# Graph network with several kinds of edge messages, 12500 nodes, 412500 edges

A Trainium2 kernel in raw Bass, and a series of changes to it. Each change is traced through the code, then its result is given.

The kernel runs a graph network as a chain of `phase` blocks, each with its own semaphores, which are cleared and followed by an all-engine barrier when the block ends. An edge pass walks 101 turns (`TURNS`) of two halves. In each half SP loads indices and attributes, the Pool gathers 16 columns of table rows into `got`, and the PE builds weight matrices or one-hot products in PSUM. The DVE forms the messages and either sums them by a segmented scan that SP stores, or in `edge_pass_scatter` prepares them for accumulation in PSUM. The loaded and gathered buffers exist once per half, and counting semaphores with thresholds taken from the turn index `i` order their reuse across engines.

## The inputs

The reference program's inputs, by name, type and shape:

~~~text
x: float32 [12500, 16]
src: int32 [412500]
dst: int32 [412500]
edge_attr_16: float32 [412500, 16]
edge_attr_6: float32 [412500, 6]
edge_attr_8: float32 [412500, 8]
edge_type_90: int32 [412500]
edge_weight: float32 [412500]
node_vec1: float32 [12500, 1]
L0_gnn_weight: float32 [16]
L0_gnn_self_loop_weight: float32 []
L1_gnn_W_msg_tp: float32 [16, 8, 16]
L1_gnn_W_msg_lin: float32 [16, 16]
L1_gnn_W_upd_tp: float32 [16, 16, 16]
L1_gnn_W_upd_lin: float32 [16, 16]
L2_gnn_Ws: float32 [16, 16]
L2_gnn_Wa: float32 [1, 48]
L2_gnn_weight: float32 [30, 16, 16]
L2_gnn_w_comp: float32 [90, 30]
L3_gnn_kW1: float32 [6, 128]
L3_gnn_kb1: float32 [128]
L3_gnn_kW2: float32 [128, 128]
L3_gnn_kb2: float32 [128]
L3_gnn_kW3: float32 [128, 256]
L3_gnn_kb3: float32 [256]
L3_gnn_root_W: float32 [4, 16, 16]
L3_gnn_root_b: float32 [4, 16]
~~~

## The kernel

This version passes the check below. Parts that the changes do not touch are left out, as marked.

~~~python
from contextlib import ExitStack, contextmanager
import numpy as np
import concourse.bass as bass
from concourse import mybir
F32 = mybir.dt.float32
I32 = mybir.dt.int32
BF16 = mybir.dt.bfloat16
F16 = mybir.dt.float16
ALU = mybir.AluOpType
ACT = mybir.ActivationFunctionType
AX = mybir.AxisListType.X
P = 128
N = 12500
E = 412500
D = 16
NQ = -(-N // P)
NP_ = P * NQ
C = 16
G = 4
GROUPS = C // G
HALVES = 2
T = -(-E // (P * C * HALVES)) * C * HALVES
EP = P * T
TURNS = T // (C * HALVES)
DD = D * D
CE = C * P
GE = G * P
RELS = 90
BASES = 30
KDIM = 128
EDIM = 6
EDGE8 = 8
DEPTH = 4
LN_EPS = 1e-5
OWNERS = P // D
RANGE = NP_ // OWNERS
BANK = 4
RCOLS = RANGE // BANK
BLOCKS = -(-NQ // 8)
class Chain:
    def __init__(self, eng, sem, base=0):
        self.eng, self.sem, self.base, self.n = eng, sem, base, 0
    def step(self, ins):
        ins.then_inc(self.sem, 1)
        self.n += 1
        self.eng.wait_ge(self.sem, self.base + self.n)
def unique(nc, name):
    return f"{name}_{nc.next_id()}"
@contextmanager
def phase(nc, *names):
    sems = [nc.alloc_semaphore(unique(nc, n)) for n in names]
    with nc.Block() as block:
        yield (block, *sems)
    nc.clear_and_free_semaphores(sems)
    nc.all_engine_barrier()
def blockwise(b):
    places = min(8, NQ - 8 * b)
    return b * 128, places, places * D
def bcast(ap, axis, n):
    v = ap.unsqueeze(axis)
    return v.broadcast_to([n if k == axis else s for k, s in enumerate(v.shape)])
def build(nc, a, out):
    with ExitStack() as ctx:
        def sb(name, shape, dt=F32, where=ctx):
            return where.enter_context(nc.sbuf_tensor(unique(nc, name), shape, dt))
        def ps(name, shape, where, dt=F32):
            return where.enter_context(nc.psum_tensor(unique(nc, name), shape, dt))
        def dram(name, shape, dt=F32):
            return nc.dram_tensor(name, shape, dt).ap()
# ... lines 70 to 114 left out
        SB = dict(locals())
# ... lines 116 to 142 left out
def constants(nc, a, SB):
# ... lines 144 to 167 left out
    with ExitStack() as ctx:
        ii = ctx.enter_context(nc.sbuf_tensor(unique(nc, "iota_i32"), [P, RANGE], I32))
        with phase(nc, "zeroed", "loaded", "iota_made", "dve_step") as (block, zeroed, loaded, iota_made, dve_step):
            @block.gpsimd
            def _(pool):
                pool.iota(ii[:, :], pattern=[[1, RANGE]], base=0, channel_multiplier=0).then_inc(iota_made, 1)
                pool.wait_ge(dve_step, 3)
                pool.iota(ii[:, 0:1], pattern=[[0, 1]], base=0, channel_multiplier=1).then_inc(iota_made, 1)
            @block.sync
            def _(sp):
                for dst, src in loads:
                    sp.dma_start(dst, src).then_inc(loaded, 16)
                sp.wait_ge(zeroed, 5)
                for dst, src in blocks:
                    sp.dma_start(dst, src).then_inc(loaded, 16)
                for sums, w in ((g("sums16"), D), (g("sums32"), 2 * D)):
                    sp.dma_start(sums[EP:EP + P, :], g("rows")[:, 0:w]).then_inc(loaded, 16)
                sp.wait_ge(loaded, 16 * (len(loads) + len(blocks) + 2))
# ... lines 186 to 214 left out
def destinations(nc, a, SB):
    cont, contz, joins = SB["cont"], SB["contz"], SB["joins"]
    with ExitStack() as ctx:
        ti = ctx.enter_context(nc.sbuf_tensor(unique(nc, "ends_i32"), [P, T], I32))
        si = ctx.enter_context(nc.sbuf_tensor(unique(nc, "starts_i32"), [P, T], I32))
        tf = ctx.enter_context(nc.sbuf_tensor(unique(nc, "ends_f32"), [P, T], F32))
        small = ctx.enter_context(nc.sbuf_tensor(unique(nc, "ends_small"), [P, 4], F32))
        diag = ctx.enter_context(nc.sbuf_tensor(unique(nc, "first_diag"), [P, P], F32))
        ones = ctx.enter_context(nc.sbuf_tensor(unique(nc, "first_ones"), [P, P], F32))
        first_row = ctx.enter_context(nc.psum_tensor(unique(nc, "first_row"), [P, P], F32))
        with phase(nc, "loaded", "loaded_src", "diag_made", "row_made", "dve_step") as (
                block, loaded, loaded_src, diag_made, row_made, dve_step):
            @block.sync
            def _(sp):
                sp.dma_start(ti[:, :], a["dst"]).then_inc(loaded, 16)
                sp.dma_start(si[:, :], a["src"]).then_inc(loaded_src, 16)
            @block.tensor
            def _(pe):
                pe.wait_ge(diag_made, 1)
                pe.matmul(first_row[:, :], ones[:, :], diag[:, :], start=True, stop=True).then_inc(row_made, 1)
            @block.vector
            def _(dve):
# ... lines 237 to 260 left out
def relation_weights(nc, a, SB):
    with ExitStack() as ctx:
        basis = ctx.enter_context(nc.sbuf_tensor(unique(nc, "basis"), [BASES, D, D], F32))
        comp = ctx.enter_context(nc.sbuf_tensor(unique(nc, "comp"), [BASES, RELS], F32))
        made = ctx.enter_context(nc.sbuf_tensor(unique(nc, "rel_made"), [RELS, D, D], F32))
        back = ctx.enter_context(nc.sbuf_tensor(unique(nc, "rel_back"), [RELS, D, D], F32))
        ws = ctx.enter_context(nc.sbuf_tensor(unique(nc, "ws"), [D, D], F32))
        wa = ctx.enter_context(nc.sbuf_tensor(unique(nc, "wa"), [D, 3], F32))
        war = ctx.enter_context(nc.sbuf_tensor(unique(nc, "wa_rep"), [D, 3, P], F32))
        p_rel = ctx.enter_context(nc.psum_tensor(unique(nc, "p_rel"), [RELS, DD], F32))
        p_vec = ctx.enter_context(nc.psum_tensor(unique(nc, "p_vec"), [P, 3 * D], F32))
        with phase(nc, "loaded", "rep_made", "pe_done", "copied", "stored", "reloaded", "dve_step") as (
                block, loaded, rep_made, pe_done, copied, stored, reloaded, dve_step):
            @block.sync
            def _(sp):
                sp.dma_start(basis[:, :, :], a["rel_basis"]).then_inc(loaded, 16)
                sp.dma_start(comp[:, :], a["rel_comp"]).then_inc(loaded, 16)
                sp.dma_start(ws[:, :], a["L2_gnn_Ws"]).then_inc(loaded, 16)
                sp.dma_start(wa[:, :], a["wa_cols"]).then_inc(loaded, 16)
                sp.wait_ge(copied, 1)
                sp.dma_start(SB["rel_flat"].rearrange("(i r o) -> r i o", i=D, r=RELS), made[:, :, :]).then_inc(stored, 16)
                sp.wait_ge(stored, 16)
                sp.dma_start(back[:, :, :], SB["rel_flat"].rearrange("(r i o) -> r i o", r=RELS, i=D)).then_inc(reloaded, 16)
            @block.tensor
            def _(pe):
                pe.wait_ge(loaded, 64)
                pe.wait_ge(rep_made, 1)
                pe.matmul(p_rel[:, :], comp[:, :], basis[:, :, :].rearrange("b i o -> b (i o)"), start=True, stop=True)
                for k in range(3):
                    mm = pe.matmul(p_vec[:, k * D:(k + 1) * D], war[:, k, :], ws[:, :], start=True, stop=True)
                mm.then_inc(pe_done, 1)
            @block.vector
            def _(dve):
                dve.wait_ge(loaded, 64)
                dve.tensor_copy(war[:, :, :], bcast(wa[:, :], 2, P)).then_inc(rep_made, 1)
                dve.wait_ge(pe_done, 1)
                dve.tensor_copy(made[:, :, :].rearrange("r i o -> r (i o)"), p_rel[:, :]).then_inc(copied, 1)
                dve.tensor_copy(SB["wvec"][:, :], p_vec[:, :])
                dve.wait_ge(reloaded, 16)
                dve.tensor_copy(SB["wrel"][:, :].rearrange("r (o i) -> r i o", i=D), back[:, :, :]).then_inc(dve_step, 1)
def layernorm(nc, SB):
    x3, h3, tmp3, stat = SB["x3"], SB["h3"], SB["tmp3"], SB["stat"]
# ... lines 303 to 305 left out
        def _(dve):
            c = Chain(dve, dve_step)
            c.step(dve.tensor_reduce(mean, x3, AX, ALU.add))
            c.step(dve.tensor_scalar(mean, mean, 1.0 / D, None, ALU.mult))
            c.step(dve.tensor_tensor(tmp3, x3, bcast(mean, 2, D), ALU.subtract))
            c.step(dve.tensor_tensor(h3, tmp3, tmp3, ALU.mult))
            c.step(dve.tensor_reduce(var, h3, AX, ALU.add))
            dve.tensor_scalar(var, var, 1.0 / D, LN_EPS, ALU.mult, ALU.add).then_inc(var_made, 1)
            dve.wait_ge(root_made, 1)
            c.step(dve.reciprocal(inv, root))
            c.step(dve.tensor_tensor(tmp3, tmp3, bcast(inv, 2, D), ALU.mult))
            c.step(dve.tensor_scalar(h3, tmp3, 0.0, None, ALU.max))
        @block.scalar
        def _(act):
            act.wait_ge(var_made, 1)
            act.activation(root, var, ACT.Sqrt).then_inc(root_made, 1)
def store_table(nc, rows, table):
    with phase(nc, "stored") as (block, stored):
        @block.sync
        def _(sp):
            sp.dma_start(table.rearrange("(p q) f -> p (q f)", p=P), rows[:, :]).then_inc(stored, 16)
            sp.wait_ge(stored, 16)
def gather_chunk(pool, dst, width, table, idx, done):
    for j in range(C):
        pool.indirect_dma_start(
            out=dst[:, j * width:(j + 1) * width], out_offset=None, in_=table,
            in_offset=bass.IndirectOffsetOnAxis(ap=idx[:, j:j + 1], axis=0)).then_inc(done, 16)
def edge_pass(nc, a, SB, kind, table):
    W = 16 if kind == "weighted" else 32
    F = 32 if kind == "relational" else 16
    sums = SB["sums32"] if F == 32 else SB["sums16"]
    sums_v = sums[0:EP, :].rearrange("(p t) f -> p (t f)", p=P)
    cont, contz = SB["cont"], SB["contz"]
    tail = SB["agg"]
    with ExitStack() as ctx:
        def sb(name, shape, dt=F32):
            return ctx.enter_context(nc.sbuf_tensor(unique(nc, name), shape, dt))
        def ps(name, shape):
            return ctx.enter_context(nc.psum_tensor(unique(nc, name), shape, F32))
# ... lines 345 to 372 left out
            hp = sb("hp", [P, C], F32)
            hq = sb("hq", [P, C], F32)
            hk = sb("hk", [P, C], F32)
            ht = sb("ht", [P, C], F32)
            hti = sb("hti", [P, C], I32)
            ohp = sb("ohp", [P, HALVES, C, P], BF16)
            ohq = sb("ohq", [P, HALVES, C, NQ], BF16)
        names = ["idx_in0", "idx_in1", "attr_in0", "attr_in1", "got_in0", "got_in1", "got_used0", "got_used1",
                 "attr_used0", "attr_used1", "w_made", "w_used", "h1_made", "h1_ready", "h2_made", "h2_ready",
                 "hot_made", "hot_used", "out_made", "stored0", "stored1", "dve_step", "consts", "turn_open"]
        with phase(nc, *names) as (block, *sems):
            S = dict(zip(names, sems))
            idx_in, attr_in, got_in, got_used, attr_used, stored = (
                [S[f"{n}0"], S[f"{n}1"]] for n in ("idx_in", "attr_in", "got_in", "got_used", "attr_used", "stored"))
            w_made, w_used, dve_step, out_made = S["w_made"], S["w_used"], S["dve_step"], S["out_made"]
            consts = S["consts"]
            attr_dmas = {"weighted": 2, "relational": 2, "kernel_net": 1}[kind]
            @block.sync
            def _(sp):
                def load(i, b, first=False):
                    k = i * HALVES + b
                    if not first:
# ... lines 395 to 405 left out
                def store(i, b):
                    k = i * HALVES + b
                    sp.wait_ge(out_made, k + 1)
                    sp.dma_start(sums_v[:, bass.ts(k, C * F)], outb[:, b, :, :].rearrange("p j f -> p (j f)")).then_inc(stored[b], 16)
                for b in range(HALVES):
                    load(0, b, first=True)
                with sp.Fori(1, TURNS) as i:
                    for b in range(HALVES):
                        load(i, b)
                        store(i - 1, b)
                for b in range(HALVES):
                    store(TURNS - 1, b)
                for b in range(HALVES):
                    sp.wait_ge(stored[b], 16 * TURNS)
            @block.gpsimd
            def _(pool):
                with pool.Fori(0, TURNS) as i:
                    for b in range(HALVES):
                        pool.wait_ge(got_used[b], i)
                        pool.wait_ge(idx_in[b], (i + 1) * 16)
                        pool.sem_inc(S["turn_open"], 1)
                        gather_chunk(pool, got[:, b, :], W, table, idx[:, b, :], got_in[b])
            @block.tensor
            def _(pe):
                if kind == "weighted":
                    pe.matmul(hist[:, :], SB["zero_b"][:, 0:P], SB["zero_b"][:, 0:NQ], start=True, stop=False, skip_group_check=True)
                    with pe.Fori(0, TURNS) as i:
                        for b in range(HALVES):
                            pe.wait_ge(S["hot_made"], i * HALVES + b + 1)
                            for j in range(C):
                                mm = pe.matmul(hist[:, :], ohp[:, b, j, :], ohq[:, b, j, :], start=False, stop=False, skip_group_check=True)
                            mm.then_inc(S["hot_used"], 1)
                    return
                def matrices(s, s2, weights, moving):
                    pe.wait_ge(w_used, s + 1)
                    for j in range(G):
                        mm = pe.matmul(wmat[s2][:, j * DD:(j + 1) * DD], weights[:, j * P:(j + 1) * P], moving, start=True, stop=True)
                    mm.then_inc(w_made, 1)
                if kind == "relational":
                    with pe.Fori(0, TURNS) as i:
                        for b in range(HALVES):
                            pe.wait_ge(S["hot_made"], i * HALVES + b + 1)
                            for g in range(GROUPS):
                                matrices(i * HALVES * GROUPS + b * GROUPS + g, g % 2, onehot[:, b, g * GE:(g + 1) * GE], SB["wrel"][:, :])
# ... lines 450 to 457 left out
                def layer2(i, n):
                    pe.wait_ge(S["h1_ready"], i * 8 + n + 3)
                    pe.wait_ge(S["h2_ready"], i * 8 + n + 1)
                    pe.matmul(h2p[n % 2][:, :], SB["k2"][:, :], h1[:, n % 2, :], start=True, stop=True).then_inc(S["h2_made"], 1)
                def layer3(i, n):
                    pe.wait_ge(S["h2_ready"], i * 8 + n + 3)
                    matrices(i * 8 + n, n % 2, h2[:, n % 2, :], SB["k3"][:, :])
# ... lines 465 to 476 left out
            def _(act):
# ... lines 478 to 483 left out
                def gelu2(i, n):
                    act.wait_ge(S["h2_made"], i * 8 + n + 3)
                    act.wait_ge(w_made, i * 8 + n + 1)
                    act.activation(h2[:, n % 2, :], h2p[n % 2][:, :], ACT.Gelu_apprx_tanh, bias=SB["b2"][:, 0:1]).then_inc(S["h2_ready"], 1)
                last = HALVES * GROUPS
# ... lines 489 to 498 left out
            def _(dve):
                early = 2 if kind == "kernel_net" else 0
                dve.memset(run[:, 1, :, :], 0.0).then_inc(consts, 1)
                dve.wait_ge(consts, 1)
                if kind != "weighted":
                    dve.sem_inc(w_used, 2)
                if kind == "kernel_net":
                    for n in ("h1_ready", "h2_ready", "h2_made", "w_made"):
                        dve.sem_inc(S[n], 2)
                def hot_relations(i, b):
                    dve.wait_ge(attr_in[b], (i + 1) * 32)
                    dve.wait_ge(w_made, i * 8 + 4 * b - 4 + early) if b else dve.wait_ge(w_made, i * 8)
                    dve.tensor_scalar(onehot[:, b, :], types[:, b, :], SB["iota_col"][0:RELS, 0:1], None, ALU.is_equal).then_inc(S["hot_made"], 1)
                def hot_places(i, b, c):
                    c.step(dve.tensor_copy(hk[:, :], keys_i[:, b, :]))
                    split_index(dve, c, hk[:, :], NQ, hp[:, :], hq[:, :], hti[:, :], ht[:, :])
                    dve.wait_ge(S["hot_used"], i * HALVES)
                    for j in range(C):
                        dve.tensor_scalar(ohp[:, b, j, :], SB["iota_b"][:, :], hp[:, j:j + 1], None, ALU.is_equal)
                        ins = dve.tensor_scalar(ohq[:, b, j, :], SB["iota_b"][:, 0:NQ], hq[:, j:j + 1], None, ALU.is_equal)
                    ins.then_inc(S["hot_made"], 1)
                def chunk(i, b, c):
                    k = i * HALVES + b
                    rows_v = got[:, b, :].rearrange("p (j f) -> p j f", f=W)
                    c.step(dve.tensor_copy(mask[:, b, :, :], bcast(contz[:, bass.ts(k, C)], 1, F)))
                    if kind == "weighted":
                        dve.wait_ge(attr_in[b], (i + 1) * 32)
                        hot_places(i, b, c)
                        dve.wait_ge(got_in[b], (i + 1) * (16 * C))
                        c.step(dve.tensor_tensor(msg[:, b, :, :], rows_v.rearrange("p j f -> p f j"), bcast(attr[:, b, :], 1, F), ALU.mult))
                        dve.sem_inc(got_used[b], 1)
                        dve.sem_inc(attr_used[b], 1)
                    else:
                        dve.wait_ge(got_in[b], (i + 1) * (16 * C))
                        s0 = i * HALVES * GROUPS + b * GROUPS
                        def product(g):
                            dve.wait_ge(w_made, s0 + g + 1 + early)
                            dve.tensor_tensor(
                                prod[:, g % 2, :].rearrange("p (j o i) -> p j o i", j=G, o=D),
# ... lines 538 to 558 left out
                    if kind != "weighted":
                        dve.sem_inc(got_used[b], 1)
                        dve.sem_inc(attr_used[b], 1)
                    c.step(dve.scalar_tensor_tensor(
                        out=msg[:, b, :, 0:1].rearrange("p f j -> p (f j)"), in0=run[:, 1 - b, :, C - 1:C].rearrange("p f j -> p (f j)"),
                        scalar=cont[:, bass.ds(k * C, 1)], in1=msg[:, b, :, 0:1].rearrange("p f j -> p (f j)"), op0=ALU.mult, op1=ALU.add))
                    c.step(dve.tensor_tensor_scan(
                        run[:, b, :, :].rearrange("p f j -> p (f j)"), mask[:, b, :, :].rearrange("p f j -> p (f j)"),
                        msg[:, b, :, :].rearrange("p f j -> p (f j)"), 0.0, ALU.mult, ALU.add))
                    dve.wait_ge(stored[b], i * 16)
                    dve.tensor_copy(outb[:, b, :, :].rearrange("p j f -> p f j"), run[:, b, :, :]).then_inc(out_made, 1)
                per_chunk = {"weighted": 15, "relational": 11, "kernel_net": 8}[kind]
                with dve.Fori(0, TURNS) as i:
                    if kind == "relational":
                        for b in range(HALVES):
                            hot_relations(i, b)
                    c = Chain(dve, dve_step, base=i * (per_chunk * HALVES))
                    for b in range(HALVES):
                        chunk(i, b, c)
                    assert c.n == per_chunk * HALVES, c.n
                dve.tensor_copy(tail[:, 0:F], run[:, HALVES - 1, :, C - 1:C].rearrange("p f j -> p (f j)"))
                if kind == "weighted":
                    dve.wait_ge(S["hot_used"], TURNS * HALVES)
                    dve.tensor_copy(SB["inv_deg"][:, :], hist[:, :])
def node_slots(nc, SB):
    deg, node_at, stat = SB["inv_deg"], SB["node_at"], SB["stat"]
    incl, has, t2 = stat[:, 0, :], stat[:, 1, :], stat[:, 2, :]
    with ExitStack() as ctx:
        ones = ctx.enter_context(nc.sbuf_tensor(unique(nc, "slot_ones"), [P, NQ], F32))
        off = ctx.enter_context(nc.psum_tensor(unique(nc, "slot_off"), [P, 1], F32))
        with phase(nc, "scanned", "offset", "dve_step") as (block, scanned, offset, dve_step):
            @block.tensor
            def _(pe):
                pe.wait_ge(scanned, 1)
                pe.matmul(off[:, :], SB["upper"][:, :], incl[:, NQ - 1:NQ], start=True, stop=True).then_inc(offset, 1)
            @block.vector
            def _(dve):
                c = Chain(dve, dve_step)
                c.step(dve.memset(ones[:, :], 1.0))
                dve.tensor_tensor_scan(incl, ones[:, :], deg[:, :], 0.0, ALU.mult, ALU.add).then_inc(scanned, 1)
                c.step(dve.tensor_scalar(has, deg[:, :], 0.0, None, ALU.is_gt))
                dve.wait_ge(offset, 1)
                c.step(dve.tensor_scalar(t2, incl, off[:, 0:1], -1.0 - EP, ALU.add, ALU.add))
                c.step(dve.tensor_tensor(t2, t2, has, ALU.mult))
                c.step(dve.tensor_scalar(node_at[:, :], t2, float(EP), None, ALU.add))
                c.step(dve.tensor_scalar(deg[:, :], deg[:, :], 1.0, None, ALU.max))
                c.step(dve.reciprocal(deg[:, :], deg[:, :]))
                c.step(dve.tensor_tensor(deg[:, :], deg[:, :], has, ALU.mult))
def collect(nc, SB, sums, F):
    agg = SB["agg"]
    with ExitStack() as ctx:
        fixed = ctx.enter_context(nc.sbuf_tensor(unique(nc, "fixed"), [P, F], F32))
        carry = ctx.enter_context(nc.psum_tensor(unique(nc, "carry"), [P, F], F32))
        with phase(nc, "carried", "fix_in", "fix_made", "fix_out", "all_in") as (block, carried, fix_in, fix_made, fix_out, all_in):
            @block.tensor
            def _(pe):
                pe.matmul(carry[:, :], SB["joins"][:, :], agg[:, 0:F], start=True, stop=True).then_inc(carried, 1)
            @block.vector
            def _(dve):
                dve.wait_ge(fix_in, 16)
                dve.wait_ge(carried, 1)
                dve.tensor_tensor(fixed[:, :], fixed[:, :], carry[:, :], ALU.add).then_inc(fix_made, 1)
            @block.gpsimd
            def _(pool):
                at = bass.IndirectOffsetOnAxis(ap=SB["fix_at"][:, 0:1], axis=0)
                pool.indirect_dma_start(out=fixed[:, :], out_offset=None, in_=sums, in_offset=at).then_inc(fix_in, 16)
                pool.wait_ge(fix_made, 1)
                pool.indirect_dma_start(out=sums, out_offset=at, in_=fixed[:, :], in_offset=None).then_inc(fix_out, 16)
                pool.wait_ge(fix_out, 16)
                for q in range(NQ):
                    pool.indirect_dma_start(
                        out=agg[:, q * F:(q + 1) * F], out_offset=None, in_=sums,
                        in_offset=bass.IndirectOffsetOnAxis(ap=SB["node_at"][:, q:q + 1], axis=0)).then_inc(all_in, 16)
                pool.wait_ge(all_in, 16 * NQ)
def node_update_0(nc, SB):
    x, h, h3, tmp, tmp3 = SB["x"], SB["h"], SB["h3"], SB["tmp"], SB["tmp3"]
# ... lines 635 to 637 left out
        def _(dve):
            c = Chain(dve, dve_step)
            c.step(dve.tensor_tensor(tmp3, agg3, bcast(SB["w_scale"][:, :], 1, NQ), ALU.mult))
            c.step(dve.scalar_tensor_tensor(out=tmp[:, :], in0=h[:, :], scalar=SB["slw"][:, 0:1], in1=tmp[:, :], op0=ALU.mult, op1=ALU.add))
            c.step(dve.tensor_tensor(tmp[:, :], tmp[:, :], h[:, :], ALU.add))
            c.step(dve.tensor_scalar(tmp[:, :], tmp[:, :], 0.0, 1.0, ALU.max, ALU.min))
            c.step(dve.tensor_tensor(x[:, :], x[:, :], tmp[:, :], ALU.add))
def edge_pass_scatter(nc, a, SB, table):
    SPLITS = 3
    HOTS = 4
    with ExitStack() as ctx:
        def sb(name, shape, dt=F32):
            return ctx.enter_context(nc.sbuf_tensor(unique(nc, name), shape, dt))
# ... lines 651 to 656 left out
        rest = sb("rest", [P, C * D])
        parts = sb("parts", [P, SPLITS, C * D], BF16)
        owner = sb("owner", [P, OWNERS, C], BF16)
        spread = sb("spread", [P, HALVES, C, SPLITS, P], BF16)
        hot = sb("hot", [P, HOTS, RANGE], BF16)
        result = sb("result", [P, RANGE])
        turned = sb("turned", [P, 13, P])
        names = ["idx_in0", "idx_in1", "attr_in0", "attr_in1", "got_in0", "got_in1", "got_used0", "got_used1",
                 "w_made", "w_used", "msg_made", "silu_made", "spread_made", "spread_used", "hot_made", "hot_used",
                 "dve_step", "consts", "turn_open"]
        with ExitStack() as pctx:
            wmat = [pctx.enter_context(nc.psum_tensor(unique(nc, f"wmat{k}"), [P, G * DD], F32)) for k in range(2)]
            acc = [pctx.enter_context(nc.psum_tensor(unique(nc, f"acc{k}"), [P, 512], F32)) for k in range(BANK)]
            with phase(nc, *names) as (block, *sems):
                S = dict(zip(names, sems))
                idx_in, attr_in, got_in, got_used = (
                    [S[f"{n}0"], S[f"{n}1"]] for n in ("idx_in", "attr_in", "got_in", "got_used"))
                w_made, w_used, consts = S["w_made"], S["w_used"], S["consts"]
                @block.sync
                def _(sp):
                    def load(i, b, first=False):
                        k = i * HALVES + b
                        if not first:
                            sp.wait_ge(got_in[b], i * (16 * C))
                            sp.wait_ge(w_made, i * 8 + (4 * b - 4))
                        sp.dma_start(idx[:, b, :], a["dst"][:, bass.ts(k, C)]).then_inc(idx_in[b], 16)
                        sp.dma_start(attr[:, b, :], a["edge_attr_8"][:, bass.ts(k, CE)]).then_inc(attr_in[b], 16)
                    for b in range(HALVES):
                        load(0, b, first=True)
                    with sp.Fori(1, TURNS) as i:
                        for b in range(HALVES):
                            load(i, b)
                @block.gpsimd
                def _(pool):
                    with pool.Fori(0, TURNS) as i:
                        for b in range(HALVES):
                            pool.wait_ge(got_used[b], i)
                            pool.wait_ge(idx_in[b], (i + 1) * 16)
                            pool.sem_inc(S["turn_open"], 1)
                            gather_chunk(pool, got[:, b, :], D, table, idx[:, b, :], got_in[b])
                @block.tensor
                def _(pe):
                    for k in range(BANK):
                        pe.matmul(acc[k][:, 0:RCOLS], SB["zero_b"][:, 0:P], SB["zero_b"][:, 0:RCOLS], start=True, stop=False, skip_group_check=True)
                    with pe.Fori(0, TURNS) as i:
                        for b in range(HALVES):
                            pe.wait_ge(attr_in[b], (i + 1) * 16)
                            for g in range(GROUPS):
                                pe.wait_ge(w_used, i * 8 + b * 4 + g + 1)
                                for j in range(G):
                                    t = g * G + j
                                    mm = pe.matmul(wmat[g % 2][:, j * DD:(j + 1) * DD], attr[:, b, t * P:(t + 1) * P], SB["wtp"][:, :], start=True, stop=True)
                                mm.then_inc(w_made, 1)
                        for b in range(HALVES):
                            pe.wait_ge(S["spread_made"], i * HALVES + b + 1)
                            for j in range(C):
                                pe.wait_ge(S["hot_made"], i * (HALVES * C) + b * C + j + 1)
                                for s in range(SPLITS):
                                    for k in range(BANK):
                                        mm = pe.matmul(acc[k][:, 0:RCOLS], spread[:, b, j, s, :], hot[:, j % HOTS, k * RCOLS:(k + 1) * RCOLS],
                                                       start=False, stop=False, skip_group_check=True)
                                mm.then_inc(S["hot_used"], 1)
                @block.scalar
                def _(act):
                    with act.Fori(0, TURNS) as i:
                        for b in range(HALVES):
                            act.wait_ge(S["msg_made"], i * HALVES + b + 1)
                            act.activation(act_msg[:, b, :], msg[:, b, :], ACT.Silu, scale=float(1.0 / np.float32(np.sqrt(D * EDGE8)))).then_inc(S["silu_made"], 1)
                @block.vector
                def _(dve):
                    dve.memset(rest[:, 0:1], 0.0).then_inc(consts, 1)
                    dve.wait_ge(consts, 1)
                    dve.sem_inc(w_used, 2)
                    dve.sem_inc(S["hot_used"], HOTS)
                    def messages(i, b, c):
# ... lines 732 to 734 left out
                        def product(g):
                            dve.wait_ge(w_made, s0 + g + 1)
                            dve.tensor_tensor(
                                prod[:, g % 2, :].rearrange("p (j o i) -> p j o i", j=G, o=D),
# ... lines 739 to 752 left out
                    def spread_out(i, b, c):
# ... lines 754 to 763 left out
                        c.step(dve.tensor_copy(parts[:, 2, :], rest[:, :]))
                        dve.wait_ge(S["hot_used"], i * (HALVES * C) + HOTS)
                        for s in range(SPLITS):
                            ins = dve.tensor_tensor(
# ... lines 768 to 771 left out
                    with dve.Fori(0, TURNS) as i:
# ... lines 773 to 775 left out
                        for b in range(HALVES):
                            spread_out(i, b, c)
                            for j in range(C):
                                dve.wait_ge(S["hot_used"], i * (HALVES * C) + b * C + j + 1)
                                dve.tensor_scalar(hot[:, j % HOTS, :], SB["iota_place"][:, :], SB["splace"][:, bass.ds(i * (HALVES * C) + b * C + j, 1)],
                                                  None, ALU.is_equal).then_inc(S["hot_made"], 1)
                        assert c.n == 20, c.n
                    dve.wait_ge(S["hot_used"], TURNS * HALVES * C + HOTS)
                    for k in range(BANK):
                        dve.tensor_copy(result[:, k * RCOLS:(k + 1) * RCOLS], acc[k][:, 0:RCOLS])
        out_v = SB["scattered"].rearrange("(o r) f -> r o f", o=OWNERS)
        with ExitStack() as pctx:
            tp = [pctx.enter_context(nc.psum_tensor(unique(nc, f"tp{k}"), [P, P], F32)) for k in range(2)]
            with phase(nc, "turned_p", "turned_s", "stored", "loaded") as (block, turned_p, turned_s, stored, loaded):
                @block.tensor
                def _(pe):
                    for n in range(13):
                        w = min(P, RANGE - n * P)
                        if n >= 2:
                            pe.wait_ge(turned_s, n - 1)
                        pe.transpose(tp[n % 2][0:w, :], result[:, n * P:n * P + w], SB["ident"][:, :]).then_inc(turned_p, 1)
                @block.vector
                def _(dve):
                    for n in range(13):
                        w = min(P, RANGE - n * P)
                        dve.wait_ge(turned_p, n + 1)
                        dve.tensor_copy(turned[0:w, n, :], tp[n % 2][0:w, :]).then_inc(turned_s, 1)
                @block.sync
                def _(sp):
                    for n in range(13):
                        w = min(P, RANGE - n * P)
                        sp.wait_ge(turned_s, n + 1)
                        sp.dma_start(out_v[n * P:n * P + w, :, :], turned[0:w, n, :].rearrange("r (o f) -> r o f", o=OWNERS)).then_inc(stored, 16)
                    sp.wait_ge(stored, 16 * 13)
                    sp.dma_start(SB["agg"][:, 0:NQ * D], SB["scattered"].rearrange("(p q) f -> p (q f)", p=P)).then_inc(loaded, 16)
                    sp.wait_ge(loaded, 16)
def node_update_1(nc, SB):
# ... lines 813 to 816 left out
    with ExitStack() as ctx:
        aggT = ctx.enter_context(nc.sbuf_tensor(unique(nc, "aggT"), [P, 2, P], F32))
        linT = ctx.enter_context(nc.sbuf_tensor(unique(nc, "linT"), [P, 2, P], F32))
        prod = ctx.enter_context(nc.sbuf_tensor(unique(nc, "uprod"), [P, 8, DD], F32))
        u = ctx.enter_context(nc.sbuf_tensor(unique(nc, "u"), [P, 2, P], F32))
        us = ctx.enter_context(nc.sbuf_tensor(unique(nc, "us"), [P, 2, P], F32))
        usT = ctx.enter_context(nc.sbuf_tensor(unique(nc, "usT"), [P, 2, P], F32))
        p1 = ctx.enter_context(nc.psum_tensor(unique(nc, "up1"), [P, 512], F32))
        p2 = ctx.enter_context(nc.psum_tensor(unique(nc, "up2"), [P, 512], F32))
        pm = [ctx.enter_context(nc.psum_tensor(unique(nc, f"upm{k}"), [P, 4 * DD], F32)) for k in range(2)]
        with phase(nc, "pe_made", "dve_made", "act_made", "dve_step") as (block, pe_made, dve_made, act_made, dve_step):
            @block.tensor
            def _(pe):
                for n in range(BLOCKS):
                    c0, places, w = blockwise(n)
                    b = 6 * n
                    if n:
                        pe.wait_ge(dve_made, b)
                    pe.transpose(p1[0:w, 0:P], agg[:, c0:c0 + w], SB["ident"][:, :]).then_inc(pe_made, 1)
                    pe.wait_ge(dve_made, b + 1)
                    pe.matmul(p1[0:w, P:2 * P], SB["bd_lin"][0:w, 0:w], aggT[0:w, 0, :], start=True, stop=True).then_inc(pe_made, 1)
                    pe.wait_ge(dve_made, b + 2)
                    for q in range(places):
                        mm = pe.matmul(pm[q // 4][:, (q % 4) * DD:(q % 4 + 1) * DD], linT[0:w, 0, :], SB["bd_upd"][0:w, q, :], start=True, stop=True)
                    mm.then_inc(pe_made, 1)
                    pe.wait_ge(act_made, n + 1)
                    pe.transpose(p2[0:w, 0:P], us[:, 0, 0:w], SB["ident"][:, :]).then_inc(pe_made, 1)
                    pe.wait_ge(dve_made, b + 5)
                    pe.matmul(p2[:, P:P + w], usT[0:w, 0, :], SB["bd_out"][0:w, 0:w], start=True, stop=True).then_inc(pe_made, 1)
            @block.scalar
            def _(act):
                for n in range(BLOCKS):
                    c0, places, w = blockwise(n)
                    act.wait_ge(dve_made, 6 * n + 4)
                    act.activation(us[:, 0, 0:w], u[:, 0, 0:w], ACT.Silu, scale=norm_upd).then_inc(act_made, 1)
            @block.vector
            def _(dve):
# ... lines 854 to 876 left out
                dve.wait_ge(dve_made, 6 * BLOCKS)
                dve.tensor_tensor(x[:, :], x[:, :], tmp[:, :], ALU.add).then_inc(dve_step, 1)
def relation_rows(nc, SB):
    h3, tmp3, rows3, stat, wvec = SB["h3"], SB["tmp3"], SB["rows3"], SB["stat"], SB["wvec"]
    with phase(nc, "dve_step") as (block, dve_step):
        @block.vector
        def _(dve):
            c = Chain(dve, dve_step)
            c.step(dve.tensor_copy(rows3[:, :, 0:D], h3))
            c.step(dve.memset(rows3[:, :, D:2 * D], 0.0))
            c.step(dve.tensor_tensor(tmp3, h3, bcast(wvec[:, 0:D], 1, NQ), ALU.mult))
            c.step(dve.tensor_reduce(stat[:, 0, :], tmp3, AX, ALU.add))
            c.step(dve.tensor_copy(rows3[:, :, D:D + 1].rearrange("p q f -> p (q f)"), stat[:, 0, :]))
            c.step(dve.tensor_tensor(tmp3, h3, bcast(wvec[:, 2 * D:3 * D], 1, NQ), ALU.mult))
            c.step(dve.tensor_reduce(stat[:, 1, :], tmp3, AX, ALU.add))
# ... lines 892 to 896 left out
        def _(dve):
            c = Chain(dve, dve_step)
            c.step(dve.tensor_tensor(tmp3, agg3[:, :, 0:D], bcast(SB["stat"][:, 1, :], 2, D), ALU.mult))
            c.step(dve.tensor_tensor(tmp3, tmp3, agg3[:, :, D:2 * D], ALU.add))
            c.step(dve.tensor_tensor(x3, x3, tmp3, ALU.add))
def kernel_rows(nc, SB, depth):
    h, tmp, rows3 = SB["h"], SB["tmp"], SB["rows3"]
    with ExitStack() as ctx:
        hT = ctx.enter_context(nc.sbuf_tensor(unique(nc, "hT"), [P, 2, P], F32))
        pt = [ctx.enter_context(nc.psum_tensor(unique(nc, f"pt{k}"), [P, P], F32)) for k in range(2)]
        pz = [ctx.enter_context(nc.psum_tensor(unique(nc, f"pz{k}"), [P, 2 * P], F32)) for k in range(2)]
        with phase(nc, "turned_p", "turned_s", "mapped", "taken", "dve_step") as (block, turned_p, turned_s, mapped, taken, dve_step):
            @block.tensor
            def _(pe):
                for n in range(BLOCKS):
                    c0, places, w = blockwise(n)
                    if n >= 2:
                        pe.wait_ge(taken, n - 1)
                    pe.transpose(pt[n % 2][0:w, :], h[:, c0:c0 + w], SB["ident"][:, :]).then_inc(turned_p, 1)
                    pe.wait_ge(turned_s, n + 1)
                    pe.matmul(pz[n % 2][:, 0:w], hT[0:w, n % 2, :], SB["bd_root"][0:w, depth, 0:w], start=True, stop=True)
                    pe.matmul(pz[n % 2][:, P:P + w], hT[0:w, n % 2, :], SB["bd_b3"][0:w, 0:w], start=True, stop=True).then_inc(mapped, 1)
            @block.vector
            def _(dve):
                dve.tensor_copy(rows3[:, :, 0:D], SB["h3"]).then_inc(dve_step, 1)
                for n in range(BLOCKS):
                    c0, places, w = blockwise(n)
                    dve.wait_ge(turned_p, n + 1)
                    if n >= 2:
                        dve.wait_ge(mapped, n - 1)
                    dve.tensor_copy(hT[0:w, n % 2, :], pt[n % 2][0:w, :]).then_inc(turned_s, 1)
                    dve.wait_ge(mapped, n + 1)
                    dve.tensor_copy(tmp[:, c0:c0 + w], pz[n % 2][:, 0:w])
                    dve.tensor_copy(rows3[:, 8 * n:8 * n + places, D:2 * D],
                                    pz[n % 2][:, P:P + w].rearrange("p (q f) -> p q f", f=D)).then_inc(taken, 1)
# ... lines 932 to 936 left out
        def _(dve):
            c = Chain(dve, dve_step)
            c.step(dve.tensor_tensor(agg3, agg3, bcast(SB["inv_deg"][:, :], 2, D), ALU.mult))
            c.step(dve.tensor_tensor(tmp3, tmp3, agg3, ALU.add))
            dve.tensor_tensor(tmp3, tmp3, bcast(SB["root_b"][:, depth, :], 1, NQ), ALU.add).then_inc(summed, 1)
        @block.scalar
        def _(act):
            act.wait_ge(summed, 1)
            act.activation(h[:, :], tmp[:, :], ACT.Gelu_apprx_tanh).then_inc(act_step, 1)
def finish(nc, SB, out):
# ... lines 947 to 949 left out
    with phase(nc, "made", "stored") as (block, made, stored):
        @block.vector
        def _(dve):
            dve.tensor_tensor(tmp[:, :], x[:, :], h[:, :], ALU.add).then_inc(made, 1)
        @block.sync
        def _(sp):
            sp.wait_ge(made, 1)
            sp.dma_start(out[0:full * NQ, :].rearrange("(p q) f -> p (q f)", q=NQ), tmp[0:full, :]).then_inc(stored, 16)
            sp.dma_start(out[full * NQ:N, :].rearrange("(a q) f -> a (q f)", a=1), tmp[full:full + 1, 0:left * D]).then_inc(stored, 16)
            sp.wait_ge(stored, 32)
def layout(inputs):
    a = {k: np.asarray(v) for k, v in inputs.items()}
    def edges(v, fill=0):
        pad = np.full((EP - E,) + v.shape[1:], fill, v.dtype)
        return np.concatenate([v, pad]).reshape((P, T) + v.shape[1:])
    def across(v):
        return np.ascontiguousarray(edges(v).transpose(2, 1, 0)).reshape(v.shape[1], EP)
# ... lines 967 to 995 left out
def kernel(**inputs):
# ... lines 997 to 1000 left out
    for name, v in layout(inputs).items():
        arrays[f"in_{name}"] = v
        aps[name] = nc.dram_tensor(f"in_{name}", v.shape, mybir.dt.from_np(v.dtype), kind="ExternalInput").ap()
    out = nc.dram_tensor("out_nodes", (N, D), F32, kind="ExternalOutput").ap()
# ... lines 1005 to 1008 left out
~~~

## The check

Each version is built for the chip and then run in the instruction-level simulator with its race detector on. The run must end, and the outputs must be finite and agree with the reference within bounds. A version can fail by a data race (a PSUM bank conflict among them), a semaphore race, a deadlock, NaN or inf, wrong values, a read of memory that it has not written, or a refusal by the build. The simulator fills memory that was never written with NaN and refuses most reads of bytes that still belong to an earlier tile.

## Change 1, to the kernel above

This one passes the check and is taken as given; a later change starts from it.

~~~diff
--- before.py
+++ after.py
@@ -379,7 +379,7 @@
             ohq = sb("ohq", [P, HALVES, C, NQ], BF16)
         names = ["idx_in0", "idx_in1", "attr_in0", "attr_in1", "got_in0", "got_in1", "got_used0", "got_used1",
                  "attr_used0", "attr_used1", "w_made", "w_used", "h1_made", "h1_ready", "h2_made", "h2_ready",
-                 "hot_made", "hot_used", "out_made", "stored0", "stored1", "dve_step", "consts", "turn_open"]
+                 "hot_made", "hot_used", "out_made", "stored0", "stored1", "dve_step", "consts"]
         with phase(nc, *names) as (block, *sems):
             S = dict(zip(names, sems))
             idx_in, attr_in, got_in, got_used, attr_used, stored = (
@@ -423,7 +423,7 @@
                     for b in range(HALVES):
                         pool.wait_ge(got_used[b], i)
                         pool.wait_ge(idx_in[b], (i + 1) * 16)
-                        pool.sem_inc(S["turn_open"], 1)
+                        pool.wait_ge(consts, 1)
                         gather_chunk(pool, got[:, b, :], W, table, idx[:, b, :], got_in[b])
             @block.tensor
             def _(pe):
@@ -692,7 +692,7 @@
                         for b in range(HALVES):
                             pool.wait_ge(got_used[b], i)
                             pool.wait_ge(idx_in[b], (i + 1) * 16)
-                            pool.sem_inc(S["turn_open"], 1)
+                            pool.wait_ge(consts, 1)
                             gather_chunk(pool, got[:, b, :], D, table, idx[:, b, :], got_in[b])
                 @block.tensor
                 def _(pe):
~~~

## Change 2, on top of change 1

~~~diff
--- before.py
+++ after.py
@@ -52,7 +52,6 @@
     with nc.Block() as block:
         yield (block, *sems)
     nc.clear_and_free_semaphores(sems)
-    nc.all_engine_barrier()
 def blockwise(b):
     places = min(8, NQ - 8 * b)
     return b * 128, places, places * D
@@ -663,7 +662,7 @@
         turned = sb("turned", [P, 13, P])
         names = ["idx_in0", "idx_in1", "attr_in0", "attr_in1", "got_in0", "got_in1", "got_used0", "got_used1",
                  "w_made", "w_used", "msg_made", "silu_made", "spread_made", "spread_used", "hot_made", "hot_used",
-                 "dve_step", "consts", "turn_open"]
+                 "dve_step", "consts"]
         with ExitStack() as pctx:
             wmat = [pctx.enter_context(nc.psum_tensor(unique(nc, f"wmat{k}"), [P, G * DD], F32)) for k in range(2)]
             acc = [pctx.enter_context(nc.psum_tensor(unique(nc, f"acc{k}"), [P, 512], F32)) for k in range(BANK)]
~~~

The change removes the `nc.all_engine_barrier()` that follows `nc.clear_and_free_semaphores(sems)` in `phase`, and drops the unused `turn_open` from the scatter pass's names. Two things are to be checked: whether every semaphore is cleared before any engine waits on or increments it in a later `phase`, and whether each phase's writes are complete and ordered before the next phase's reads without that barrier.

`phase` takes its semaphores from `nc.alloc_semaphore`, runs the block, then calls `nc.clear_and_free_semaphores(sems)`, which zeroes the counts and makes the numbers available to the next phase. In `constants` the semaphore `iota_made` ends at 2, from two `pool.iota` instructions. In `destinations` the PE's first instruction is `pe.wait_ge(diag_made, 1)`, and a reused number that still holds 2 meets it.

The clear is an instruction on one engine's stream, and the other engines run their own. The removed `nc.all_engine_barrier()` was where all streams met after it. Without that line nothing in `phase` orders the clear before the PE's wait. If the wait comes first, it passes on the old count and the matmul reads `diag` and `ones` before they are made. If the clear comes after the new increment, that count is lost and the PE can wait for ever.

The second place rests on the same numbers: `sp.wait_ge(stored, 16)` and `pool.wait_ge(all_in, 16 * NQ)` prove completion only when their counts start from 0. Dropping `turn_open` is harmless, since the scatter Pool loop already uses `consts`.

Verdict: it fails with a semaphore race.

Result: the version failed with a semaphore race.

~~~text
SemaphoreRace: PE (I-237) waits for semaphore $102 diag_made_226 >= 1 but is not ordered after Pool (I-216) (cleared it to 0), which can make it false again: on hardware the wait may pass before that, after it, or never.
~~~

## Change 3, to the kernel above

~~~diff
--- before.py
+++ after.py
@@ -325,6 +325,10 @@
         def _(sp):
             sp.dma_start(table.rearrange("(p q) f -> p (q f)", p=P), rows[:, :]).then_inc(stored, 16)
             sp.wait_ge(stored, 16)
+def turns(eng, body):
+    body(0, True)
+    with eng.Fori(1, TURNS) as i:
+        body(i, False)
 def gather_chunk(pool, dst, width, table, idx, done):
     for j in range(C):
         pool.indirect_dma_start(
@@ -419,12 +423,14 @@
                     sp.wait_ge(stored[b], 16 * TURNS)
             @block.gpsimd
             def _(pool):
-                with pool.Fori(0, TURNS) as i:
+                def turn(i, first):
                     for b in range(HALVES):
-                        pool.wait_ge(got_used[b], i)
+                        if not first:
+                            pool.wait_ge(got_used[b], i)
                         pool.wait_ge(idx_in[b], (i + 1) * 16)
                         pool.sem_inc(S["turn_open"], 1)
                         gather_chunk(pool, got[:, b, :], W, table, idx[:, b, :], got_in[b])
+                turns(pool, turn)
             @block.tensor
             def _(pe):
                 if kind == "weighted":
@@ -505,25 +511,27 @@
                 if kind == "kernel_net":
                     for n in ("h1_ready", "h2_ready", "h2_made", "w_made"):
                         dve.sem_inc(S[n], 2)
-                def hot_relations(i, b):
+                def hot_relations(i, b, first):
                     dve.wait_ge(attr_in[b], (i + 1) * 32)
-                    dve.wait_ge(w_made, i * 8 + 4 * b - 4 + early) if b else dve.wait_ge(w_made, i * 8)
+                    if not first:
+                        dve.wait_ge(w_made, i * 8 + (4 * b - 4))
                     dve.tensor_scalar(onehot[:, b, :], types[:, b, :], SB["iota_col"][0:RELS, 0:1], None, ALU.is_equal).then_inc(S["hot_made"], 1)
-                def hot_places(i, b, c):
+                def hot_places(i, b, c, first):
                     c.step(dve.tensor_copy(hk[:, :], keys_i[:, b, :]))
                     split_index(dve, c, hk[:, :], NQ, hp[:, :], hq[:, :], hti[:, :], ht[:, :])
-                    dve.wait_ge(S["hot_used"], i * HALVES)
+                    if not first:
+                        dve.wait_ge(S["hot_used"], i * HALVES + (b - 1))
                     for j in range(C):
                         dve.tensor_scalar(ohp[:, b, j, :], SB["iota_b"][:, :], hp[:, j:j + 1], None, ALU.is_equal)
                         ins = dve.tensor_scalar(ohq[:, b, j, :], SB["iota_b"][:, 0:NQ], hq[:, j:j + 1], None, ALU.is_equal)
                     ins.then_inc(S["hot_made"], 1)
-                def chunk(i, b, c):
+                def chunk(i, b, c, first):
                     k = i * HALVES + b
                     rows_v = got[:, b, :].rearrange("p (j f) -> p j f", f=W)
                     c.step(dve.tensor_copy(mask[:, b, :, :], bcast(contz[:, bass.ts(k, C)], 1, F)))
                     if kind == "weighted":
                         dve.wait_ge(attr_in[b], (i + 1) * 32)
-                        hot_places(i, b, c)
+                        hot_places(i, b, c, first)
                         dve.wait_ge(got_in[b], (i + 1) * (16 * C))
                         c.step(dve.tensor_tensor(msg[:, b, :, :], rows_v.rearrange("p j f -> p f j"), bcast(attr[:, b, :], 1, F), ALU.mult))
                         dve.sem_inc(got_used[b], 1)
@@ -565,17 +573,19 @@
                     c.step(dve.tensor_tensor_scan(
                         run[:, b, :, :].rearrange("p f j -> p (f j)"), mask[:, b, :, :].rearrange("p f j -> p (f j)"),
                         msg[:, b, :, :].rearrange("p f j -> p (f j)"), 0.0, ALU.mult, ALU.add))
-                    dve.wait_ge(stored[b], i * 16)
+                    if not first:
+                        dve.wait_ge(stored[b], i * 16)
                     dve.tensor_copy(outb[:, b, :, :].rearrange("p j f -> p f j"), run[:, b, :, :]).then_inc(out_made, 1)
                 per_chunk = {"weighted": 15, "relational": 11, "kernel_net": 8}[kind]
-                with dve.Fori(0, TURNS) as i:
+                def turn(i, first):
                     if kind == "relational":
                         for b in range(HALVES):
-                            hot_relations(i, b)
+                            hot_relations(i, b, first)
                     c = Chain(dve, dve_step, base=i * (per_chunk * HALVES))
                     for b in range(HALVES):
-                        chunk(i, b, c)
+                        chunk(i, b, c, first)
                     assert c.n == per_chunk * HALVES, c.n
+                turns(dve, turn)
                 dve.tensor_copy(tail[:, 0:F], run[:, HALVES - 1, :, C - 1:C].rearrange("p f j -> p (f j)"))
                 if kind == "weighted":
                     dve.wait_ge(S["hot_used"], TURNS * HALVES)
@@ -688,12 +698,14 @@
                             load(i, b)
                 @block.gpsimd
                 def _(pool):
-                    with pool.Fori(0, TURNS) as i:
+                    def turn(i, first):
                         for b in range(HALVES):
-                            pool.wait_ge(got_used[b], i)
+                            if not first:
+                                pool.wait_ge(got_used[b], i)
                             pool.wait_ge(idx_in[b], (i + 1) * 16)
                             pool.sem_inc(S["turn_open"], 1)
                             gather_chunk(pool, got[:, b, :], D, table, idx[:, b, :], got_in[b])
+                    turns(pool, turn)
                 @block.tensor
                 def _(pe):
                     for k in range(BANK):
~~~

The change adds `turns`, which runs turn 0 outside the loop without its buffer-reuse waits on the Pool and on `edge_pass`'s DVE, and makes the `w_made` and `hot_used` thresholds depend on the half. Two things are to be checked: whether those thresholds cover the last matmul reading the `onehot`, `ohp` and `ohq` half being overwritten, and whether each wait skipped in turn 0 guards a buffer not yet in use.

`matrices` raises `w_made` once per group, 4 per half and 8 per turn, on the last matmul of the group. Half `b` of turn `i - 1` therefore ends at 8(i-1) + 4b + 4 = 8i + 4b - 4, exactly the new threshold `i * 8 + (4 * b - 4)` that guards `onehot[:, b]`. In the weighted kind the PE raises `hot_used` once per half, so the same half of turn `i - 1` ends at 2(i-1) + b + 1, which is `i * HALVES + (b - 1)`. The Trainium skill's TensorE page says that matmuls complete in program order, so each count covers the earlier matmuls reading that half of `onehot`, `ohp` and `ohq`.

In turn 0 the old thresholds on `got_used`, `w_made`, `hot_used` and `stored` were all 0, so the skipped waits held nothing: no earlier turn has used `got`, the one-hot halves or `outb`. `turns` then runs turns 1 to 100. `Chain` starts at base 0 and then at `per_chunk * HALVES` per turn, so the `dve_step` counts join, and `idx_in` and `got_in` keep their `i + 1` thresholds.

Verdict: it passes the check.

Result: the version passed the check.

## Change 4, on top of change 3

~~~diff
--- before.py
+++ after.py
@@ -423,14 +423,12 @@
                     sp.wait_ge(stored[b], 16 * TURNS)
             @block.gpsimd
             def _(pool):
-                def turn(i, first):
+                with pool.Fori(0, TURNS) as i:
                     for b in range(HALVES):
-                        if not first:
-                            pool.wait_ge(got_used[b], i)
+                        pool.wait_ge(got_used[b], i)
                         pool.wait_ge(idx_in[b], (i + 1) * 16)
                         pool.sem_inc(S["turn_open"], 1)
                         gather_chunk(pool, got[:, b, :], W, table, idx[:, b, :], got_in[b])
-                turns(pool, turn)
             @block.tensor
             def _(pe):
                 if kind == "weighted":
~~~

The change puts `edge_pass`'s Pool gathers back into one loop from turn 0 with an unconditional wait on `got_used`, while the DVE keeps its peeled first turn. Two things are to be checked: whether the wait on `got_used[b]` lets turn 0 through and holds later gathers until `got` is consumed, and whether the DVE's peeled and looped turns together produce the counts the Pool expects.

The Pool loop runs `i` from 0 to 100 and begins each half with `pool.wait_ge(got_used[b], i)`. At `i` = 0 the threshold is 0, so turn 0 passes with `got_used` at its cleared value. At turn `i` it asks for `i` counts, one per earlier turn of that half. In the weighted kind `dve.sem_inc(got_used[b], 1)` follows the `c.step` that reads `rows_v`, and `c.step` waits for that instruction's completion. In the other kinds the increment stands in `chunk` under `if kind != "weighted":`. A gather into `got[:, b, :]` is thus held until the DVE has counted the previous rows as used.

On the DVE, `turns` calls `body(0, True)` once and then loops from 1 to 100. `chunk` raises `got_used[b]` in either form, since `first` guards only reuse waits. That gives 1 + 100 = 101 counts per half, and the Pool's last wait needs 100. In the other direction the Pool issues 16 gathers of 16 per half and turn, so `got_in[b]` reaches 256(i + 1), the value that the peeled turn and the looped turns both wait for.

Verdict: it passes the check.

Result: the version passed the check.
